# A change to a kernel

A Trainium2 kernel in raw Bass. Each change is traced through the code before it is run; then its result is given, and at the end why.

## The inputs

From the reference program:

~~~python
kernel_name = 'mk_conv_seq_d4_conv_nchw16_r2_0ba20d'
~~~

The reference program's inputs, by name, type and shape:

~~~text
x: float32 [1, 16, 64, 64]
L0_conv_style: float32 [1, 16, 64, 64]
L1_conv_pn_g: float32 [1024]
L1_conv_pn_b: float32 [1024]
L1_conv_Wqk_p: float32 [1024, 2048]
L1_conv_Wv_p: float32 [1024, 1024]
L1_conv_conv_p_w: float32 [128, 1, 3, 3]
L1_conv_conv_p_b: float32 [128]
L1_conv_Wout_p: float32 [1024, 1024]
L1_conv_pln_g: float32 [1024]
L1_conv_pln_b: float32 [1024]
L1_conv_Wqk_w: float32 [1024, 2048]
L1_conv_wn_g: float32 [16384]
L1_conv_wn_b: float32 [16384]
L1_conv_Wv_w: float32 [16384, 1024]
L1_conv_conv_w_w: float32 [128, 1, 3, 3]
L1_conv_conv_w_b: float32 [128]
L1_conv_Wout_w: float32 [1024, 16384]
L2_conv_w1: float32 [16, 16, 3, 3]
L2_conv_b1: float32 [16]
L2_conv_w2: float32 [16, 16, 3, 3]
L2_conv_b2: float32 [16]
L3_conv_pn_g: float32 [1024]
L3_conv_pn_b: float32 [1024]
L3_conv_Wqk_p: float32 [1024, 2048]
L3_conv_Wv_p: float32 [1024, 1024]
L3_conv_conv_p_w: float32 [128, 1, 3, 3]
L3_conv_conv_p_b: float32 [128]
L3_conv_Wout_p: float32 [1024, 1024]
L3_conv_pln_g: float32 [1024]
L3_conv_pln_b: float32 [1024]
L3_conv_Wqk_w: float32 [1024, 2048]
L3_conv_wn_g: float32 [16384]
L3_conv_wn_b: float32 [16384]
L3_conv_Wv_w: float32 [16384, 1024]
L3_conv_conv_w_w: float32 [128, 1, 3, 3]
L3_conv_conv_w_b: float32 [128]
L3_conv_Wout_w: float32 [1024, 16384]
~~~

## The kernel

This version passes the check below. Parts that the changes do not touch are left out, as marked.

~~~python
from contextlib import ExitStack
import numpy as np
import concourse.bass as bass
from concourse import mybir
F32 = mybir.dt.float32
ALU = mybir.AluOpType
ACT = mybir.ActivationFunctionType
AX = mybir.AxisListType
P = 128
C, IMG = 16, 64
HEADS = 8
XM = P // C
NX8 = IMG // XM
WIN = 32
NWIN = (IMG // WIN) ** 2
TOK = (IMG // XM) ** 2
PD = XM * XM * C
KT = PD // P
WD = WIN * WIN * C
SLOT = 2048
QUARTER = 4
HALF = 8
TURN = 2 * HALF
BANK = 512
EPS = 1e-5
SCALE = float(P) ** -0.5
OFF = -1e30
N_QKP, N_VP, N_QKW, N_OUTP = PD * 2 * PD // (P * SLOT), PD * PD // (P * SLOT), PD * 2 * PD // (P * SLOT), PD * PD // (P * SLOT)
N_VW, N_OUTW = WD * PD // (P * SLOT), PD * WD // (P * SLOT)
S_QKP = 0
S_VP = S_QKP + N_QKP
S_QKW = S_VP + N_VP
S_OUTP = S_QKW + N_QKW
S_VW = S_OUTP + N_OUTP
S_OUTW = S_VW + N_VW
PER_LAYER = S_OUTW + N_OUTW
TURNS = N_VW // TURN
GROUP = PD // P
N_HALVES = (TURN + N_VW + N_OUTW) // HALF
assert TURNS * TURN == N_VW == N_OUTW and HALF == GROUP and S_VW == TURN + 2 * QUARTER
WIDE = 384
LAST_PIECES = ((0, WIDE, 0, 4), (0, WIDE, 4, 6), (0, WIDE, 6, 8), (WIDE, BANK, 0, 4), (WIDE, BANK, 4, 7), (WIDE, BANK, 7, 8))
def piece_at(n):
    at = sum(4 * (c1 - c0) * (h1 - h0) for c0, c1, h0, h1 in LAST_PIECES[:n])
    c0, c1, h0, h1 = LAST_PIECES[n]
    return at, at + 4 * (c1 - c0) * (h1 - h0)
assert piece_at(len(LAST_PIECES) - 1)[1] == HALF * SLOT
CONST = {}
_at = 0
for _name, _n in (("blur", IMG), ("pool", 32), ("mask_p", TOK), ("band", 3 * XM), ("edge", 2),
                  ("mask_w", 32), ("spread", P), ("repeat", P)):
    CONST[_name] = (_at, _n)
    _at += _n
N_CONST = _at
C_LOW = CONST["mask_w"][0]
LOW = 32
V_WNG, V_WNB, V_PNG, V_PNB, V_PLG, V_PLB, V_CPB, V_CWB, V_CPW, V_CWW = 0, 128, 256, 264, 272, 280, 288, 289, 290, 299
N_VEC = 308
N_L2 = 2 * 9 * C + 2
N_TABLE = 2 * N_VEC + C_LOW
N_LOW = N_CONST - C_LOW + N_L2
def constants():
    c = np.zeros((P, N_CONST), np.float32)
    def put(name, a):
        c[:a.shape[0], CONST[name][0]:CONST[name][0] + a.shape[1]] = a
    p = np.arange(P)
    g = np.exp(-0.5 * ((np.arange(13) - 6.0) / 2.0) ** 2)
    g /= g.sum()
    blur = np.zeros((IMG, IMG))
    for y in range(IMG):
        for k in range(13):
            s = abs(y + k - 6)
            blur[y, 2 * (IMG - 1) - s if s >= IMG else s] += g[k]
    put("blur", np.concatenate([blur.T, blur.T]))
    put("pool", np.equal.outer(p // 64 * C + p % C, np.arange(32)) / 16.0)
    t = np.arange(TOK)
    win, place = t // 32 * 2 + t // 4 % 2, t // 8 % 4 * 4 + t % 4
    put("mask_p", np.where(np.equal.outer(np.tile(win, 2), win), 0.0, OFF))
    q = np.arange(32)
    put("mask_w", np.where(np.equal.outer(q // 4, q // 4), 0.0, OFF))
    put("spread", np.tile(np.equal.outer(q, place // 2 * 4 + win), (1, 2)))
# ... lines 82 to 85 left out
def build(nc, images, table_in, low_in, ends, halves, last, out, windows_last):
    with ExitStack() as ctx:
        def sb(name, *shape):
            return ctx.enter_context(nc.sbuf_tensor(name, list(shape), F32))
        def sem(name):
            return ctx.enter_context(nc.semaphore(name))
# ... lines 92 to 98 left out
        area = [sb(f"area{i}", P, 512) for i in range(10)]
# ... lines 100 to 105 left out
        py = sb("py", P, 16, NX8)
# ... lines 107 to 122 left out
        wv_rows = sb("wv_rows", 32, P)
        wf_t = sb("wf_t", P, HEADS, 32)
        zeros = sb("zeros", P, P)
        warm = sb("warm", P, 2)
        ident = sb("ident", P, P)[:, :]
        ones = sb("ones", P, P)[:, :]
        bank = [ctx.enter_context(nc.psum_tensor(f"bank{i}", [P, BANK], F32)) for i in range(8)]
        def cc(name, rows=P):
            a, n = CONST[name]
            if a >= C_LOW:
                return low[0:rows, a - C_LOW:a - C_LOW + n]
            return table[0:rows, 2 * N_VEC + a:2 * N_VEC + a + n]
# ... lines 135 to 138 left out
        pixels = image[:, 1:IMG + 1, 1:NX8 + 1]
        residual = area[9][:, :].rearrange("p (s j w) -> p s j w", s=4, w=32)
        def a3(i, n):
            return area[i][:, :].rearrange("p (a b) -> p a b", b=n)
# ... lines 143 to 146 left out
        slots_used = sem("slots_used")
        last_landed = [sem(f"last_landed{n}") for n in range(len(LAST_PIECES))]
        wide_ready, narrow_ready, wide_copied = sem("wide_ready"), sem("narrow_ready"), sem("wide_copied")
        last_stored = sem("last_stored")
        pads_zeroed = sem("pads_zeroed")
        ident_built = sem("ident_built")
# ... lines 153 to 158 left out
        residual_ready = sem("residual_ready")
        rows_turned, rows_copied, rows_stored = sem("rows_turned"), sem("rows_copied"), sem("rows_stored")
        last_copied = sem("last_copied")
        (image_ready, sums, py_ready, pool_ready, pooled_copied, pool_sums, centered, centered_pl, sq_ready, sqw_ready, sqp_ready,
         var_sums, var_ready, std_ready, gained, gained_w, fl_ready, pln_ready, xwn_ready, q_copied,
# ... lines 164 to 180 left out
        l0_part = front[:, C * IMG:2 * C * IMG].rearrange("p (s n) -> p s n", s=2)
        l0_blur = front[:, 2 * C * IMG:2 * C * IMG + 4 * BANK].rearrange("p (s n) -> p s n", s=2)
        out_rows = extra[0:IMG, 0:2 * BANK]
        def slot_of(s):
            if s < QUARTER or S_VW - QUARTER <= s < S_VW:
                return extra[:, s % QUARTER * SLOT:(s % QUARTER + 1) * SLOT]
            at = (s - (QUARTER if s < S_VW else S_VW)) % TURN * SLOT
            return ring[:, at:at + SLOT]
        def used(L, s):
            return L * PER_LAYER + s
        def added(L, g=0):
            return L * (2 + 2 * TURNS) + 2 + g
        LAST = WIN - 4
        block = ctx.enter_context(nc.Block())
        @block.sync
        def _(sp):
            sp.dma_start(l0_in[:, :, :], images).then_inc(images_landed, 16)
            sp.dma_start(table[:, :], table_in).then_inc(table_landed, 16)
            def load_end(L, n):
                sp.dma_start(extra[:, :], ends[2 * L + n]).then_inc(extra_landed, 16)
            def load_half(L, t, b, lo=0, hi=HALF):
                sp.dma_start(ring[:, (b * HALF + lo) * SLOT:(b * HALF + hi) * SLOT],
                             halves[t * 2 + (L * N_HALVES + 2 + b)][:, lo * SLOT:hi * SLOT]).then_inc(half_landed[b], 16)
            for L in range(2):
                load_end(L, 0)
                if L == 0:
                    sp.dma_start(low[:, :], low_in).then_inc(low_landed, 16)
                if L:
                    sp.wait_ge(slots_used, used(L, -HALF))
                load_half(L, -1, 0)
                if L:
                    sp.wait_ge(slots_used, used(L, 0))
                else:
                    sp.wait_ge(image_turned, 1)
                load_half(L, -1, 1)
                sp.wait_ge(slots_used, used(L, QUARTER))
                load_end(L, 1)
                sp.wait_ge(slots_used, used(L, 2 * QUARTER))
                load_half(L, 0, 0, 0, QUARTER)
                sp.wait_ge(slots_used, used(L, 3 * QUARTER))
                load_half(L, 0, 0, QUARTER, HALF)
                sp.wait_ge(slots_used, used(L, 5 * QUARTER))
                load_half(L, 0, 1)
                with sp.Fori(1, 2 * TURNS - L) as t:
                    for b in range(2):
                        sp.wait_ge(slots_used, t * TURN + (used(L, S_VW) + b * HALF - HALF))
                        load_half(L, t, b)
            t = 2 * TURNS - 1
            sp.wait_ge(slots_used, used(1, S_VW) + t * TURN - HALF)
            load_half(1, t, 0)
            for n, landed in enumerate(last_landed):
                lo, hi = piece_at(n)
                sp.wait_ge(slots_used, used(1, S_VW) + t * TURN - HALF + (hi + SLOT - 1) // SLOT)
                sp.dma_start(ring[:, HALF * SLOT + lo:HALF * SLOT + hi], last[:, lo:hi]).then_inc(landed, 16)
            sp.wait_ge(rows_copied, 2)
            for wy in range(2):
                sp.dma_start(out[wy], out_rows[wy * WIN:wy * WIN + LAST, :]).then_inc(rows_stored, 16)
            sp.wait_ge(wide_copied, 1)
            sp.dma_start(windows_last[:, 0:WIDE], area[5][:, 0:WIDE]).then_inc(rows_stored, 16)
            sp.wait_ge(last_copied, 1)
            sp.dma_start(windows_last[:, WIDE:BANK], area[5][:, WIDE:BANK]).then_inc(last_stored, 16)
            sp.wait_ge(last_stored, 16)
            sp.wait_ge(rows_stored, 16 * 3)
        @block.tensor
        def _(pe):
            mm = nc.tensor.matmul
            def turn(dst, src, rows=P):
                return mm(dst, src, ident[0:rows, 0:rows], start=True, stop=True, is_transpose=True)
            def half_there(L, t, b):
                fills = (N_HALVES // 2 + 1, N_HALVES // 2)[b]
                before = 1 if t is None else (3, 2)[b]
                pe.wait_ge(half_landed[b], (0 if t is None else t) * 16 + 16 * (L * fills + before))
            def first_there(L, s):
                if s in (0, S_VW - QUARTER):
                    pe.wait_ge(extra_landed, 16 * (2 * L + (2 if s else 1)))
                elif s in (QUARTER, QUARTER + HALF):
                    half_there(L, None, s // HALF)
            pe.wait_ge(blur_y_built, 1)
            pe.wait_ge(images_landed, 16)
            for pair in range(8):
                m = mm(bank[pair // 4][:, pair % 4 * P:pair % 4 * P + P], l0_in[:, 2 * pair:2 * pair + 2, :].rearrange("p c x -> p (c x)"),
                       blur_y, start=True, stop=True)
            m.then_inc(blurred_y, 1)
            pe.wait_ge(squared, 1)
            for pair in range(8):
                m = mm(bank[2 + pair // 4][:, pair % 4 * P:pair % 4 * P + P], l0_sq[:, 2 * pair:2 * pair + 2, :].rearrange("p c x -> p (c x)"),
                       blur_y, start=True, stop=True)
            m.then_inc(blurred_y2, 1)
            pe.wait_ge(blur_x_built, 1)
            for sq, img, dst in ((0, 0, 5), (1, 0, 7), (0, 1, 6), (1, 1, 0)):
                pe.wait_ge(blur_copied, 1)
                if sq:
                    pe.wait_ge(blur2_copied, 2)
                for pair in range(8):
                    for xh in range(2):
                        m = mm(bank[dst][xh * 64:xh * 64 + 64, pair * 64:pair * 64 + 64],
                               l0_blur[:, sq, pair * P + img * 64:pair * P + img * 64 + 64], blur_x[:, xh, :], start=True, stop=True)
                m.then_inc(field_ready, 1)
            pe.wait_ge(ident_built, 2)
            for xh in range(2):
                m = mm(bank[4][xh * 64:xh * 64 + 64, :], ident[0:IMG, 0:IMG],
                       l0_in[0:IMG].rearrange("p c (a h b) -> p c a h b", h=2, b=4)[:, :, :, xh, :], start=True, stop=True)
            m.then_inc(field_ready, 1)
            pe.wait_ge(l0_done, 1)
            for x8 in range(NX8):
                for xh in range(2):
                    m = mm(bank[4][xh * 64:xh * 64 + 64, x8 * 64:x8 * 64 + 64], l0_blur[:, 1, x8 * 64:x8 * 64 + 64], ident[:, xh * 64:xh * 64 + 64],
                           start=True, stop=True)
            m.then_inc(image_turned, 1)
            pe.wait_ge(pads_zeroed, 1)
            pe.wait_ge(low_landed, 16)
            mm(bank[7][:, 0:N_L2], cc("repeat", C), l2[:, :], start=True, stop=True).then_inc(l2_repeated, 1)
            with pe.Fori(0, 2) as L:
                pe.wait_ge(image_ready, L + 1)
                mm(bank[0][:, :], ones, pixels, start=True, stop=True).then_inc(sums, 1)
                pe.wait_ge(py_ready, L + 1)
                pe.wait_ge(table_landed, 16)
                for q in range(4):
                    m = mm(bank[3][32 * q:32 * q + 32, 0:32], cc("pool"), py[:, :, :].rearrange("p y (w q) -> p q y w", q=4)[:, q],
                           start=True, stop=True)
                m.then_inc(pool_ready, 1)
                pe.wait_ge(sq_ready, L + 1)
                mm(bank[0][:, :], ones, area[1][:, :], start=True, stop=True).then_inc(var_sums, 1)
                pe.wait_ge(pooled_copied, L + 1)
                mm(bank[2][:, 0:32], ones, pooled[:, :, :, :].rearrange("p a b c -> p (a b c)"), start=True, stop=True).then_inc(pool_sums, 1)
                pe.wait_ge(sqw_ready, L + 1)
                mm(bank[1][:, :], ones, area[3][:, :], start=True, stop=True).then_inc(var_sums, 1)
                pe.wait_ge(sqp_ready, L + 1)
                mm(bank[3][:, 128:160], ones, pooled_q[:, :, :].rearrange("p a b -> p (a b)"), start=True, stop=True).then_inc(var_sums, 1)
                fl = a3(0, TOK)
                pe.wait_ge(fl_ready, L + 1)
# ... lines 312 to 326 left out
                def qk_of_windows(lo, hi):
                    for s in range(lo, hi):
                        first_there(L, s)
                        w = slot_of(s)
                        for j in range(4):
                            m = mm(bank[7][32 * j:32 * j + 32, :], pooled_n[:, s - S_QKW, :], w[:, j * BANK:(j + 1) * BANK],
                                   start=(s == S_QKW), stop=(s == S_OUTP - 1))
                        m.then_inc(slots_used, 1)
                    return m
# ... lines 336 to 345 left out
                for h in range(HEADS):
                    m = mm(bank[3][h // 4 * 64:h // 4 * 64 + 64, h % 4 * 64:h % 4 * 64 + 64], a3(7, TOK)[:, h, :], a3(8, TOK)[:, h, :],
                           start=True, stop=True)
                m.then_inc(scores_ready, 1)
                qk_of_windows(S_QKW + 3, S_OUTP)
# ... lines 351 to 358 left out
                pe.wait_ge(pt_copied, L + 1)
                for h in range(HEADS):
                    b, h2, hh, a = h % 2, h // 2, h // 4, h % 4 // 2
                    m = mm(bank[5 + b][:, h2 * 64:h2 * 64 + 64], area[6][b * 64:b * 64 + 64, h2 * P:h2 * P + P],
                           area[7][b * 64:b * 64 + 64, a * P + hh * 64:a * P + hh * 64 + 64], start=True, stop=True)
                m.then_inc(attn_ready, 1)
                pe.wait_ge(wqkt_copied, L + 1)
                mm(bank[3][0:32, 256:288], wqk_t[:, 0, :], wqk_t[:, 1, :], start=True, stop=True).then_inc(wscores_ready, 1)
                pe.wait_ge(pf_ready, L + 1)
                for s in range(S_OUTP, S_VW):
                    first_there(L, s)
                    w = slot_of(s).rearrange("p (t f n) -> p t f n", t=2, f=2)
                    for t in range(2):
                        h = 2 * (s - S_OUTP) + t
                        for f in range(2):
                            m = mm(bank[4][f * 64:f * 64 + 64, :], a3(8, TOK)[:, h, :], w[:, t, f], start=(h == 0), stop=(h == HEADS - 1))
                    m.then_inc(slots_used, 1)
                pe.wait_ge(nds_ready, L + 1)
                mm(bank[3][:, 320:321], cc("spread", 32), wstat[:, 4:5], start=True, stop=True)
                turn(bank[3][0:32, 288:320], ww[:, 2, :], rows=32).then_inc(nds_turned, 1)
                mm(bank[0][:, :], zeros[:, :], area[9][:, :], start=True, stop=False)
                with pe.Fori(0, TURNS) as i:
                    for k in range(TURN):
# ... lines 382 to 385 left out
                        for j in range(4):
                            at = k % 8 * 8 + j // 2 * 4
                            m = mm(bank[0][32 * j:32 * j + 4, :], stage[:, k // 8, at:at + 4], w[:, j], start=False, stop=False)
                        m.then_inc(slots_used, 1)
                mm(bank[0][:, :], zeros[:, :], area[9][:, :], start=False, stop=True).then_inc(wv_ready, 1)
                pe.wait_ge(outp_scaled, L + 1)
                for s8 in range(4):
                    m = turn(bank[5][:, s8 * P:s8 * P + P], area[5][:, s8 * P:s8 * P + P])
                m.then_inc(outp_turned, 1)
                pe.wait_ge(wv_copied, L + 1)
# ... lines 396 to 400 left out
                pe.wait_ge(wvr_copied, L + 1)
                mm(bank[2][:, P:P + 32], wv_rows[:, :], nds_t[:, :], start=True, stop=True).then_inc(wattn_ready, 1)
                def group(L, i, g):
                    for h in range(GROUP):
                        if h == 0 and g == 0:
                            pe.wait_ge(wf_ready, L + 1)
                        if h == 0:
                            half_there(L, i + TURNS, g)
                        w = slot_of(S_OUTW + g * GROUP + h).rearrange("p (j n) -> p j n", j=4)
                        for j in range(4):
                            m = mm(bank[6 + g][32 * j:32 * j + 32, :], wf_t[:, h, :], w[:, j],
                                   start=(h == 0), stop=(h == GROUP - 1))
                        m.then_inc(slots_used, 1)
                    return m
                def turn_group(copied, g):
                    pe.wait_ge(group_copied, copied)
                    for s8 in range(4):
                        m = turn(bank[4 + g][:, s8 * P:s8 * P + P], area[4 + g][:, s8 * P:s8 * P + P])
                    m.then_inc(group_turned, 1)
                with pe.Fori(0, TURNS - L) as i:
                    for g in range(2):
                        group(L, i, g)
                        turn_group(i * 2 + (2 * TURNS * L + g + 1), g)
                with pe.If(L < 1):
                    def conv(n, src, dst):
                        def rows(dy, dx8):
                            return src[:, dy:dy + IMG, 1 + dx8:1 + dx8 + NX8]
                        mm(dst[:, :], taps[:, n, 0, :], rows(0, 0), start=True, stop=False)
                        for dy in range(3):
                            mm(dst[0:32, :], taps_edge[:, n, dy, 0, :], rows(dy, -1), start=False, stop=False)
                            mm(dst[96:128, :], taps_edge[:, n, dy, 1, :], rows(dy, 1), start=False, stop=False)
                        mm(dst[:, :], taps[:, n, 1, :], rows(1, 0), start=False, stop=False)
                        return mm(dst[:, :], taps[:, n, 2, :], rows(2, 0), start=False, stop=True)
                    pe.wait_ge(taps_built, 1)
                    pe.wait_ge(group_added, added(0, 2 * TURNS))
                    conv(0, image, bank[0]).then_inc(conv1_ready, 1)
                    pe.wait_ge(hidden_ready, 1)
                    conv(1, hidden, bank[1]).then_inc(conv2_ready, 1)
            def last_piece(n):
                c0, c1, h0, h1 = LAST_PIECES[n]
                lo, hi = piece_at(n)
                pe.wait_ge(last_landed[n], 16)
                w = ring[:, HALF * SLOT + lo:HALF * SLOT + hi].rearrange("p (h j n) -> p h j n", j=4, n=c1 - c0)
                for h in range(h0, h1):
                    for j in range(4):
                        dst = bank[6][32 * j:32 * j + 32, 0:c1 - c0] if c0 else bank[7][32 * j:32 * j + 32, c0:c1]
                        m = mm(dst, wf_t[:, h, :], w[:, h - h0, j], start=(h == 0 and c0 == 0), stop=(h == HEADS - 1))
                return m
            group(1, TURNS - 1, 0)
            last_piece(0)
            turn_group(4 * TURNS - 1, 0)
            last_piece(1)
            pe.wait_ge(group_added, added(1, 2 * TURNS - 1))
            for x8 in range(NX8):
                m = turn(bank[x8 // 4][0:IMG, x8 % 4 * P:x8 % 4 * P + P], pixels[:, :, x8])
                if x8 % 4 == 3:
                    m.then_inc(rows_turned, 1)
            pe.wait_ge(residual_ready, 1)
            for s8 in range(4):
                for j in range(4):
                    if s8 < 3:
                        mm(bank[7][32 * j:32 * j + 32, s8 * P:s8 * P + P], residual[:, s8, j, :], ident, start=False, stop=False)
                    else:
                        mm(bank[6][32 * j:32 * j + 32, 0:P], residual[:, s8, j, :], ident, start=True, stop=False)
            last_piece(2).then_inc(wide_ready, 1)
            last_piece(3)
            last_piece(4)
            last_piece(5).then_inc(narrow_ready, 1)
        @block.scalar
        def _(act):
            sc = nc.scalar
            act.wait_ge(table_landed, 16)
            act.wait_ge(blurs_zeroed, 1)
            for i in range(2):
                half = slice(i * IMG, i * IMG + IMG)
                m = sc.copy(blur_x[half, :, i * 32:i * 32 + 32].rearrange("p h (a b) -> p h a b", b=4),
                            cc("blur")[half].rearrange("p (a h b) -> p h a b", h=2, b=4))
            m.then_inc(blur_x_built, 1)
            act.wait_ge(pads_zeroed, 1)
            sc.activation(warm[:, 0:1], zeros[:, 0:1], ACT.Sqrt)
            act.wait_ge(blurred_y, 1)
            for i in range(2):
                m = sc.copy(l0_blur[:, 0, i * BANK:(i + 1) * BANK], bank[i][:, :])
            m.then_inc(blur_copied, 1)
            act.wait_ge(blurred_y2, 1)
            sc.copy(l0_blur[:, 1, 0:BANK], bank[2][:, :]).then_inc(blur2_copied, 1)
            for i in range(2):
                act.wait_ge(field_ready, 2 * i + 1)
                sc.activation(l0_part[:, i], bank[5 + i][:, :], ACT.Square).then_inc(mean_sq, 1)
            for i in range(2):
                act.wait_ge(l0_var, i + 1)
                sc.activation(l0_part[:, i], l0_part[:, i], ACT.Sqrt).then_inc(l0_std, 1)
            for L in range(2):
                act.wait_ge(centered, 2 * L + 1)
                sc.activation(area[1][:, :], area[0][:, :], ACT.Square).then_inc(sq_ready, 1)
                act.wait_ge(centered, 2 * L + 2)
                sc.activation(area[3][:, :], area[2][:, :], ACT.Square).then_inc(sqw_ready, 1)
                act.wait_ge(centered_pl, L + 1)
                sc.activation(pooled_q[:, :, :], pooled_c[:, :, :], ACT.Square).then_inc(sqp_ready, 1)
                for i, cols in enumerate((slice(0, TOK), slice(TOK, TOK + 8))):
                    act.wait_ge(var_ready, 2 * L + i + 1)
                    sc.activation(stats[:, 2, cols], stats[:, 1, cols], ACT.Sqrt).then_inc(std_ready, 1)
                if L == 0:
                    act.wait_ge(l2_repeated, 1)
                    sc.copy(l2_rep[:, :], bank[7][:, 0:N_L2]).then_inc(l2_rep_copied, 1)
                sc.activation(warm[:, 1:2], zeros[:, 0:1], ACT.Exp)
                act.wait_ge(slots_used, used(L, S_VP))
                sc.copy(area[4][:, :], bank[4][:, :]).then_inc(q_copied, 1)
                act.wait_ge(slots_used, used(L, S_QKW))
                sc.copy(area[6][:, :], bank[6][:, :]).then_inc(v_copied, 1)
                act.wait_ge(qkv_turned, 3 * L + 1)
                act.wait_ge(xwn_ready, L + 1)
                sc.copy(area[7][:, :], bank[0][:, :]).then_inc(qt_copied, 1)
                act.wait_ge(sub_ready, L + 1)
                sc.activation(area[4][:, 0:256], area[4][:, 0:256], ACT.Exp).then_inc(exp_ready, 1)
                act.wait_ge(slots_used, used(L, S_OUTP))
                sc.copy(area[5][:, :], bank[7][:, :]).then_inc(wqk_copied, 1)
                act.wait_ge(probs_turned, L + 1)
                sc.copy(area[7][:, 0:256], bank[4][:, 0:256]).then_inc(pt_copied, 1)
                act.wait_ge(wsub_ready, L + 1)
                sc.activation(ww[:, 0, :], ww[:, 0, :], ACT.Exp).then_inc(wexp_ready, 1)
                sc.activation(warm[:, 0:1], zeros[:, 0:1], ACT.Sqrt)
                with act.Fori(0, TURNS) as i:
                    for half in range(2):
                        act.wait_ge(slots_used, i * TURN + (used(L, S_VW) + 8 * half - 8))
                        sc.copy(stage[:, half, :], area[2][:, bass.ds(i * 128 + 64 * half, 64)]).then_inc(staged, 1)
                act.wait_ge(wv_ready, L + 1)
                act.wait_ge(probs_turned, L + 1)
                sc.copy(area[4][:, :], bank[0][:, :]).then_inc(wv_copied, 1)
                act.wait_ge(wv_turned, L + 1)
                act.wait_ge(outp_turned, L + 1)
                def copy_group(i, g):
                    act.wait_ge(slots_used, i * TURN + used(L, S_OUTW + GROUP * (g + 1)))
                    act.wait_ge(group_added, i * 2 + added(L, g - 1))
                    sc.copy(area[4 + g][:, :], bank[6 + g][:, :]).then_inc(group_copied, 1)
                with act.Fori(0, TURNS - L) as i:
                    for g in range(2):
                        copy_group(i, g)
                if L == 0:
                    act.wait_ge(conv1_ready, 1)
                    sc.activation(hidden[:, 1:IMG + 1, 1:NX8 + 1], bank[0][:, :].rearrange("p (y x) -> p y x", x=NX8), ACT.Relu,
                                  bias=l2_rep[:, N_L2 - 2:N_L2 - 1]).then_inc(hidden_ready, 1)
            copy_group(TURNS - 1, 0)
            act.wait_ge(rows_turned, 2)
            sc.copy(out_rows[:, BANK:2 * BANK], bank[1][0:IMG, :]).then_inc(rows_copied, 1)
            act.wait_ge(wide_ready, 1)
            sc.copy(area[5][:, 0:WIDE], bank[7][:, 0:WIDE]).then_inc(wide_copied, 1)
        @block.gpsimd
        def _(pool):
            g = nc.gpsimd
            g.memset(ones, 1.0).then_inc(ident_built, 1)
            pool.wait_ge(ident_built, 1)
            g.affine_select(ident, ones, [[1, P]], ALU.is_equal, 0.0, base=0, channel_multiplier=-1).then_inc(ident_built, 1)
            for buf in (image, hidden, v_pad, wv_pad, pooled_n, wf_t, taps_edge, zeros, area[9], conv_p, conv_w):
                shape = buf[tuple(slice(None) for _ in buf.shape)]
                m = g.memset(shape, 0.0)
            m.then_inc(pads_zeroed, 1)
            for L in range(2):
                vv = vec[:, L, :]
                pool.wait_ge(table_landed, 16)
                pool.wait_ge(centered, 2 * L + 1)
                if L:
                    pool.wait_ge(wv_ready, L)
                g.tensor_tensor(a3(8, TOK), a3(0, TOK), vv[:, V_PNG:V_PNG + 8].unsqueeze(2).to_broadcast([P, 8, TOK]), ALU.mult).then_inc(gained, 1)
                pool.wait_ge(centered, 2 * L + 2)
                g.tensor_tensor(a3(7, NWIN), a3(2, NWIN), vv[:, V_WNG:V_WNG + P].unsqueeze(2).to_broadcast([P, P, NWIN]), ALU.mult).then_inc(gained_w, 1)
        @block.vector
        def _(dve):
            v = nc.vector
            steps = [0]
            def then(ins):
                steps[0] += 1
                ins.then_inc(dve_step, 1)
                dve.wait_ge(dve_step, steps[0])
            v.memset(blurs[:, :], 0.0).then_inc(blurs_zeroed, 1)
            dve.wait_ge(table_landed, 16)
            dve.wait_ge(blurs_zeroed, 1)
            for i in range(2):
                half = slice(i * IMG, i * IMG + IMG)
                m = v.tensor_copy(blur_y[half, half], cc("blur")[half])
            m.then_inc(blur_y_built, 1)
            dve.wait_ge(images_landed, 16)
            v.tensor_tensor(l0_sq[:, :, :], l0_in[:, :, :], l0_in[:, :, :], ALU.mult).then_inc(squared, 1)
            dve.wait_ge(blurred_y2, 1)
            v.tensor_copy(l0_blur[:, 1, BANK:2 * BANK], bank[3][:, :]).then_inc(blur2_copied, 1)
            mean_c = area[6][:, :]
            dve.wait_ge(mean_sq, 1)
            then(v.tensor_copy(mean_c, bank[5][:, :]))
            for i, (sq, fields) in enumerate(((7, 2), (0, 4))):
                dve.wait_ge(field_ready, fields)
                dve.wait_ge(mean_sq, i + 1)
                then(v.tensor_tensor(l0_part[:, i], bank[sq][:, :], l0_part[:, i], ALU.subtract))
                v.tensor_scalar(l0_part[:, i], l0_part[:, i], 0.0, None, ALU.max).then_inc(l0_var, 1)
                if i == 0:
                    dve.wait_ge(l0_std, 1)
                    then(v.tensor_scalar(l0_part[:, 0], l0_part[:, 0], EPS, None, ALU.add))
                    then(v.reciprocal(l0_part[:, 0], l0_part[:, 0]))
            work = l0_blur[:, 0, 0:BANK]
            dve.wait_ge(field_ready, 5)
            then(v.tensor_tensor(work, bank[4][:, :], mean_c, ALU.subtract))
            then(v.tensor_tensor(work, work, l0_part[:, 0], ALU.mult))
            dve.wait_ge(l0_std, 2)
            then(v.scalar_tensor_tensor(work, l0_part[:, 1], EPS, work, ALU.add, ALU.mult))
            v.tensor_tensor(l0_blur[:, 1, 0:BANK].rearrange("p (x8 xl c) -> p c x8 xl", xl=4, c=C),
                            work.rearrange("p (c x8 xl) -> p c x8 xl", c=C, xl=4),
                            bank[6][:, :].rearrange("p (c x8 xl) -> p c x8 xl", c=C, xl=4), ALU.add).then_inc(l0_done, 1)
# ... lines 607 to 609 left out
            def build_taps():
# ... lines 611 to 613 left out
                for n in range(2):
                    w = l2_rep[:, n * 9 * C:(n + 1) * 9 * C].rearrange("p (y x c) -> p y x c", y=3, x=3)
                    for dx in range(3):
                        dst = taps[:, n] if dx == 0 else tap_tmp
                        for dy in range(3):
                            m = v.tensor_tensor(dst[:, dy, :].rearrange("p (x c) -> p x c", c=C), w[:, dy, dx, :].unsqueeze(1).to_broadcast([P, XM, C]),
                                                band[:, dx, :].unsqueeze(2).to_broadcast([P, XM, C]), ALU.mult)
                        then(m)
# ... lines 622 to 627 left out
            def softmax(L, x, part, subtracted, exp_done, shape, meanwhile=None):
                def wide(i):
                    return part[i].unsqueeze(len(shape) - 1).to_broadcast(shape) if len(shape) == 3 else part[i].to_broadcast(shape)
                then(v.tensor_reduce(part[0], x, AX.X, ALU.max))
                v.tensor_tensor(x, x, wide(0), ALU.subtract).then_inc(subtracted, 1)
                if meanwhile:
                    meanwhile()
                dve.wait_ge(exp_done, L + 1)
                then(v.tensor_reduce(part[1], x, AX.X, ALU.add))
                then(v.reciprocal(part[2], part[1]))
                return v.tensor_tensor(x, x, wide(2), ALU.mult)
            for L in range(2):
# ... lines 640 to 643 left out
                mean, rstd = stats[:, 0, :], stats[:, 3, :]
                patch, win, pool = slice(0, TOK), slice(TOK, TOK + 4), slice(TOK + 4, TOK + 8)
                then(v.tensor_reduce(mean[:, patch].rearrange("p (y x) -> p y x", x=8), bank[0][:, :].rearrange("p (y i x) -> p y x i", i=8, x=8), AX.X, ALU.add))
                then(v.tensor_scalar(mean[:, patch], mean[:, patch], 1.0 / PD, None, ALU.mult))
# ... lines 648 to 661 left out
                dve.wait_ge(pool_sums, L + 1)
                then(v.tensor_reduce(mean[:, pool].rearrange("p (y x) -> p y x", x=2), bank[2][:, 0:32].rearrange("p (y h x) -> p y x h", h=8, x=2), AX.X, ALU.add))
                then(v.tensor_scalar(mean[:, pool], mean[:, pool], 1.0 / PD, None, ALU.mult))
                v.tensor_tensor(pooled_c[:, :, :].rearrange("p h (y x) -> p y h x", x=2), pooled[:, :, :, :],
                                mean[:, pool].rearrange("p (y x) -> p y x", x=2).unsqueeze(2).to_broadcast([P, 2, 8, 2]), ALU.subtract).then_inc(centered_pl, 1)
                dve.wait_ge(var_sums, 3 * L + 1)
                then(v.tensor_reduce(stats[:, 1, patch], bank[0][:, :].rearrange("p (i t) -> p t i", t=TOK), AX.X, ALU.add))
# ... lines 669 to 677 left out
                v.tensor_scalar(stats[:, 1, win], stats[:, 1, win], 1.0 / WD, EPS, ALU.mult, ALU.add)
                v.tensor_scalar(stats[:, 1, pool], stats[:, 1, pool], 1.0 / PD, EPS, ALU.mult, ALU.add).then_inc(var_ready, 1)
                dve.wait_ge(std_ready, 2 * L + 2)
                then(v.reciprocal(rstd[:, TOK:TOK + 8], stats[:, 2, TOK:TOK + 8]))
# ... lines 682 to 701 left out
                def conv_taps(lo, hi):
                    for n in range(lo, hi):
                        tap = taps9[n]
                        at = (2 + tap // 3 - 1) * 5 + tap % 3 - 1
                        src = flat[:, at:at + 159 * 5].rearrange("p (a b) -> p a b", b=5)[:, :, 0:4]
                        wt = vv[:, V_CPW + tap:V_CPW + tap + 1]
                        if n == 0:
                            then(v.tensor_scalar(conv_p[:, 0:159, 0:4], src, wt, vv[:, V_CPB:V_CPB + 1], ALU.mult, ALU.add))
                        else:
                            then(v.scalar_tensor_tensor(conv_p[:, 0:159, 0:4], src, wt, conv_p[:, 0:159, 0:4], ALU.mult, ALU.add))
                conv_taps(0, 3)
# ... lines 713 to 736 left out
                then(softmax(L, ww[:, 0, :], [wstat[:, n:n + 1] for n in range(3)], wsub_ready, wexp_ready, [32, 32]))
                i32 = ident[0:32, 0:32]
                then(v.tensor_tensor(ww[:, 3, :], ww[:, 0, :], i32, ALU.mult))
                then(v.tensor_reduce(wstat[:, 3:4], ww[:, 3, :], AX.X, ALU.add))
# ... lines 741 to 762 left out
                for n, tap in enumerate(taps9):
# ... lines 764 to 766 left out
                    if n == 0:
                        then(v.tensor_scalar(conv_w[:, 0:23, 0:2], src, wt, vv[:, V_CWB:V_CWB + 1], ALU.mult, ALU.add))
                    else:
                        then(v.scalar_tensor_tensor(conv_w[:, 0:23, 0:2], src, wt, conv_w[:, 0:23, 0:2], ALU.mult, ALU.add))
                dve.wait_ge(wattn_ready, L + 1)
                v.tensor_tensor(wf_t[:, :, 0:4].rearrange("p h (y x) -> p h y x", x=2), bank[2][:, P:P + 32].rearrange("p (h y x) -> p h y x", y=2, x=2),
                                conv_w[:, :, :].rearrange("p (h y) x -> p h y x", y=3)[:, :, 0:2, 0:2], ALU.add).then_inc(wf_ready, 1)
                dve.wait_ge(outp_turned, L + 1)
# ... lines 775 to 777 left out
                    for wx in range(2):
                        m = v.tensor_tensor(rows[:, f, wx], part[:, f, wx], rows[:, f, wx], ALU.add)
                    m.then_inc(group_added, 1)
                dve.wait_ge(group_added, added(L))
                def add_group(i, g):
                    dve.wait_ge(group_turned, i * 2 + (2 * TURNS * L + g + 1))
                    grp = bank[4 + g][:, :].rearrange("p (s j w) -> p w j s", s=4, w=32)
                    for wy in range(2):
                        y = 1 + wy * WIN + 4 * g
                        rows = bass.ds(i * 8 + y, 4) if not isinstance(i, int) else slice(i * 8 + y, i * 8 + y + 4)
                        dst = image[:, rows, 1:1 + NX8].rearrange("p j (x s) -> p x j s", s=4)
                        m = v.tensor_tensor(dst, grp[:, 2 * wy:2 * wy + 2], dst, ALU.add)
                    m.then_inc(group_added, 1)
                if L == 1:
                    for wy in range(2):
                        y = wy * WIN + LAST
                        m = v.tensor_copy(residual.rearrange("p s j w -> p w j s")[:, 2 * wy:2 * wy + 2],
                                          pixels[:, y:y + 4, :].rearrange("p j (x s) -> p x j s", s=4))
                    m.then_inc(residual_ready, 1)
                with dve.Fori(0, TURNS - L) as i:
                    for g in range(2):
                        add_group(i, g)
                if L == 0:
                    dve.wait_ge(conv2_ready, 1)
                    v.scalar_tensor_tensor(pixels, bank[1][:, :].rearrange("p (y x) -> p y x", x=NX8), l2_rep[:, N_L2 - 1:N_L2], pixels,
                                           ALU.add, ALU.add).then_inc(image_ready, 1)
            add_group(TURNS - 1, 0)
            dve.wait_ge(rows_turned, 1)
            v.tensor_copy(out_rows[:, 0:BANK], bank[0][0:IMG, :]).then_inc(rows_copied, 1)
            dve.wait_ge(narrow_ready, 1)
            v.tensor_copy(area[5][:, WIDE:BANK], bank[6][:, 0:BANK - WIDE]).then_inc(last_copied, 1)
def in_tiles(w, tiles):
    return w.reshape(-1, tiles, P, w.shape[1]).transpose(0, 2, 1, 3).reshape(-1, P, tiles * w.shape[1])
def kernel(**inputs):
    import concourse.bacc as bacc
    from concourse.bass_utils import run_bass_kernel_spmd
    def arr(name):
        return np.ascontiguousarray(inputs[name])
    nc = bacc.Bacc("TRN2", target_bir_lowering=False, num_devices=1, dynamic_dma_scratch_size=256)
    arrays = {}
    def dram(name, a):
        arrays[name] = np.ascontiguousarray(a)
        return nc.dram_tensor(name, a.shape, mybir.dt.from_np(a.dtype), kind="ExternalInput").ap()
    columns, first, rest = [], [], []
    for n in ("L1_conv", "L3_conv"):
        v = {k: arr(f"{n}_{k}") for k in ("pn_g", "pn_b", "pln_g", "pln_b", "conv_p_b", "conv_w_b", "conv_p_w", "conv_w_w", "wn_g", "wn_b")}
        columns += [v[k].reshape(P, P).T for k in ("wn_g", "wn_b")]
        columns += [v[k].reshape(-1, P).T for k in ("pn_g", "pn_b", "pln_g", "pln_b", "conv_p_b", "conv_w_b")]
        columns += [v[k].reshape(P, 9) for k in ("conv_p_w", "conv_w_w")]
        slots = np.concatenate([in_tiles(arr(f"{n}_{k}"), SLOT // arr(f"{n}_{k}").shape[1]) for k in ("Wqk_p", "Wv_p", "Wqk_w", "Wout_p")])
        first += [slots[a:a + QUARTER].transpose(1, 0, 2).reshape(1, P, -1) for a in (0, S_VW - QUARTER)]
        rest += [slots[a:a + HALF].transpose(1, 0, 2).reshape(1, P, -1) for a in (QUARTER, QUARTER + HALF)]
        rest += [in_tiles(arr(f"{n}_Wv_w"), HALF * SLOT // PD)]
        out_w = arr(f"{n}_Wout_w")
        rest += [in_tiles(out_w[:, at:at + SLOT], HALF) for at in range(0, WD, SLOT)]
    tail = out_w[:, WD - SLOT:].reshape(HEADS, P, 4, BANK)
    last = dram("last", np.concatenate([tail[h0:h1, :, :, c0:c1].transpose(1, 0, 2, 3).reshape(P, -1) for c0, c1, h0, h1 in LAST_PIECES], 1))
    ends, halves = dram("ends", np.concatenate(first)), dram("halves", np.concatenate(rest)[:-1])
    l2w = np.concatenate([arr(f"L2_conv_{k}").transpose(1, 2, 3, 0).reshape(C, 9 * C) for k in ("w1", "w2")]
                         + [arr(f"L2_conv_{k}").reshape(C, 1) for k in ("b1", "b2")], 1)
    images = dram("images", np.concatenate([arr("x")[0], arr("L0_conv_style")[0]], 1).transpose(1, 0, 2))
    const = constants()
    table = dram("table_in", np.concatenate(columns + [const[:, :C_LOW]], 1))
    low = dram("low_in", np.concatenate([const[:LOW, C_LOW:], np.pad(l2w, ((0, LOW - C), (0, 0)))], 1))
    out = nc.dram_tensor("out", (2, WIN - 4, IMG * C), F32, kind="ExternalOutput").ap()
    windows_last = nc.dram_tensor("windows_last", (P, WIN * C), F32, kind="ExternalOutput").ap()
    build(nc, images, table, low, ends, halves, last, out, windows_last)
    r = run_bass_kernel_spmd(nc, [arrays], core_ids=[0]).results[0]
    last = r["windows_last"].reshape(4, 32, WIN * C)[:, 0:NWIN].reshape(4, 2, 2, WIN, C).transpose(1, 0, 2, 3, 4).reshape(2, 4, IMG, C)
    rows = np.concatenate([r["out"].reshape(2, WIN - 4, IMG, C), last], 1)
    return np.ascontiguousarray(rows.reshape(IMG, IMG, C).transpose(2, 0, 1))[None]
~~~

## The check

Each version is built for the chip and then run in the instruction-level simulator with its race detector on. The run must end, and the outputs must be finite and agree with the reference within bounds. A version can fail by a data race, a semaphore race, a deadlock, NaN or inf, wrong values, a read of memory that it has not written, or a refusal by the build. The simulator fills memory that was never written with NaN and refuses most reads of bytes that still belong to an earlier tile.

## Change 1, to the kernel above

~~~diff
--- before.py
+++ after.py
@@ -39,7 +39,8 @@
 N_HALVES = (TURN + N_VW + N_OUTW) // HALF
 assert TURNS * TURN == N_VW == N_OUTW and HALF == GROUP and S_VW == TURN + 2 * QUARTER
 WIDE = 384
-LAST_PIECES = ((0, WIDE, 0, 4), (0, WIDE, 4, 6), (0, WIDE, 6, 8), (WIDE, BANK, 0, 4), (WIDE, BANK, 4, 7), (WIDE, BANK, 7, 8))
+SPLIT = 4
+LAST_PIECES = ((0, BANK, 0, SPLIT), (0, WIDE, SPLIT, 6), (0, WIDE, 6, 8), (WIDE, BANK, SPLIT, 7), (WIDE, BANK, 7, 8))
 def piece_at(n):
     at = sum(4 * (c1 - c0) * (h1 - h0) for c0, c1, h0, h1 in LAST_PIECES[:n])
     c0, c1, h0, h1 = LAST_PIECES[n]
@@ -239,8 +240,6 @@
             sp.dma_start(windows_last[:, 0:WIDE], area[5][:, 0:WIDE]).then_inc(rows_stored, 16)
             sp.wait_ge(last_copied, 1)
             sp.dma_start(windows_last[:, WIDE:BANK], area[5][:, WIDE:BANK]).then_inc(last_stored, 16)
-            sp.wait_ge(last_stored, 16)
-            sp.wait_ge(rows_stored, 16 * 3)
         @block.tensor
         def _(pe):
             mm = nc.tensor.matmul
@@ -444,7 +443,7 @@
                 for h in range(h0, h1):
                     for j in range(4):
                         dst = bank[6][32 * j:32 * j + 32, 0:c1 - c0] if c0 else bank[7][32 * j:32 * j + 32, c0:c1]
-                        m = mm(dst, wf_t[:, h, :], w[:, h - h0, j], start=(h == 0 and c0 == 0), stop=(h == HEADS - 1))
+                        m = mm(dst, wf_t[:, h, :], w[:, h - h0, j], start=(h == (SPLIT if c0 else 0)), stop=(h == HEADS - 1))
                 return m
             group(1, TURNS - 1, 0)
             last_piece(0)
@@ -458,14 +457,10 @@
             pe.wait_ge(residual_ready, 1)
             for s8 in range(4):
                 for j in range(4):
-                    if s8 < 3:
-                        mm(bank[7][32 * j:32 * j + 32, s8 * P:s8 * P + P], residual[:, s8, j, :], ident, start=False, stop=False)
-                    else:
-                        mm(bank[6][32 * j:32 * j + 32, 0:P], residual[:, s8, j, :], ident, start=True, stop=False)
+                    mm(bank[7][32 * j:32 * j + 32, s8 * P:s8 * P + P], residual[:, s8, j, :], ident, start=False, stop=False)
             last_piece(2).then_inc(wide_ready, 1)
             last_piece(3)
-            last_piece(4)
-            last_piece(5).then_inc(narrow_ready, 1)
+            last_piece(4).then_inc(narrow_ready, 1)
         @block.scalar
         def _(act):
             sc = nc.scalar
@@ -544,7 +539,7 @@
             act.wait_ge(rows_turned, 2)
             sc.copy(out_rows[:, BANK:2 * BANK], bank[1][0:IMG, :]).then_inc(rows_copied, 1)
             act.wait_ge(wide_ready, 1)
-            sc.copy(area[5][:, 0:WIDE], bank[7][:, 0:WIDE]).then_inc(wide_copied, 1)
+            sc.copy(area[5][:, :], bank[7][:, :]).then_inc(wide_copied, 1)
         @block.gpsimd
         def _(pool):
             g = nc.gpsimd
@@ -564,6 +559,8 @@
                 g.tensor_tensor(a3(8, TOK), a3(0, TOK), vv[:, V_PNG:V_PNG + 8].unsqueeze(2).to_broadcast([P, 8, TOK]), ALU.mult).then_inc(gained, 1)
                 pool.wait_ge(centered, 2 * L + 2)
                 g.tensor_tensor(a3(7, NWIN), a3(2, NWIN), vv[:, V_WNG:V_WNG + P].unsqueeze(2).to_broadcast([P, P, NWIN]), ALU.mult).then_inc(gained_w, 1)
+            pool.wait_ge(rows_stored, 16 * 3)
+            pool.wait_ge(last_stored, 16)
         @block.vector
         def _(dve):
             v = nc.vector
@@ -805,7 +802,8 @@
             dve.wait_ge(rows_turned, 1)
             v.tensor_copy(out_rows[:, 0:BANK], bank[0][0:IMG, :]).then_inc(rows_copied, 1)
             dve.wait_ge(narrow_ready, 1)
-            v.tensor_copy(area[5][:, WIDE:BANK], bank[6][:, 0:BANK - WIDE]).then_inc(last_copied, 1)
+            dve.wait_ge(wide_copied, 1)
+            v.tensor_tensor(area[5][:, WIDE:BANK], bank[6][:, 0:BANK - WIDE], area[5][:, WIDE:BANK], ALU.add).then_inc(last_copied, 1)
 def in_tiles(w, tiles):
     return w.reshape(-1, tiles, P, w.shape[1]).transpose(0, 2, 1, 3).reshape(-1, P, tiles * w.shape[1])
 def kernel(**inputs):
~~~

### Trace

Step 1, the hunks in order.
- Constants: `SPLIT = 4`. `LAST_PIECES` goes from six entries to five; the first covers all 512 columns for heads 0 to 3. This touches `last_landed`, ring half 1, and the DRAM tensor `last`.
- Sync: the final waits on `last_stored` and `rows_stored` go away.
- `last_piece`: the `start` expression changes, on banks 6 and 7.
- Residual matmuls: all four `s8` blocks go to bank 7 with `start=False`. Only pieces 2, 3 and 4 follow, and `narrow_ready` moves to piece 4.
- Scalar: the last copy takes all 512 columns of bank 7 into `area[5]`.
- Gpsimd: it gains waits for `rows_stored` 48 and `last_stored` 16.
- Vector: it gains a wait on `wide_copied`, and the copy becomes an add of bank 6 and `area[5][:, 384:512]`.

Step 2, the piece table. The sizes are 4*512*4 = 8192, 4*384*2 = 3072, 3072 again, 4*128*3 = 1536 and 4*128*1 = 512. The offsets are 0, 8192, 11264, 14336 and 15872, ending at 16384 = 8*2048, so the assertion holds. Are all heads and columns covered once? Columns 0:384 get heads 0-3, 4-5 and 6-7. Columns 384:512 get heads 0-3, 4-6 and 7. Every pair appears exactly once.

Step 3, host packing. `tail[h0:h1, :, :, c0:c1].transpose(1, 0, 2, 3)` gives P, h, j, n. The kernel views `ring[...]` as `"p (h j n)"` with `n=c1 - c0`. For piece 0 that is 4*4*512 = 8192, which agrees. `in range(h0, h1)` indexes `h - h0`, so it stays inside the view.

Step 4, refill of ring half 1. Can a piece land over weights still in use? The wait adds `(hi + SLOT - 1) // SLOT`: 4 for 8192, 6 for 11264, 7 for 14336, 8 for 15872 and 8 for 16384. Each slot a piece touches was consumed before its DMA issues. Those counts come from turn t-1, which PE finishes in the loop before `group(1, TURNS - 1, 0)`, so nothing waits on itself. Each piece has its own semaphore and `pe.wait_ge(last_landed[n], 16)` waits for the full count. `last_piece(4)` is the last of five indices.

Step 5, is bank 7 free at piece 0? Its last ordinary group was g=1 of the last loop trip. `turn_group` there waited on `group_copied`, incremented by Scalar's copy out of bank 7. PE is past that wait before the tail starts, so widening the write to 512 columns meets no reader.

Step 6, written bits of bank 7. Piece 0 at h=0 has `start=(h == (SPLIT if c0 else 0))`, true with c0=0, once for each j. The j values are separate 32-partition quadrants, so no start clears another's bits. All 512 columns are overwritten and their bits set. Heads 1 to 3 add. Piece 1 has h=4,5 and c0=0, so start is false and it adds to 0:384. The residual blocks at 0:128, 128:256, 256:384 and 384:512 all find set bits and add. Piece 2 adds heads 6 and 7 to 0:384. Column 384 onward therefore ends as heads 0-3 plus the residual.

Step 7, bank 6. Piece 3 has c0=384 and starts at h=4, with start true for each j; columns 0:128 are overwritten. Heads 5 and 6 add, and piece 4 adds head 7 with stop. The residual's former `start=True` on bank 6 is gone, and this start replaces it. Who read bank 6 last? `copy_group(TURNS - 1, 0)`, and `turn_group(4 * TURNS - 1, 0)` waits for it: 2*TURNS + 2*(TURNS-1) + 1 = 4*TURNS-1. Piece 3 comes after that wait.

Step 8, the stop flag. Columns 384:512 of bank 7 now receive no matmul with `stop=True`: piece 0 ends at h=3, and the residual has `stop=False`. Piece 2's matmuls with stop at h=7 write 0:384 only. Does a read of them go wrong? The Trainium skill's PSUM page says `last_mm` behaves as 0x0, with no observable effect, and that a synchronised read of a partial sum is allowed. The values are thus complete at the read. The kernel's `mm(... zeros ... stop=True)` before `wv_ready` shows an author closing a group explicitly, so a simulator check on open groups would be the one exposure. No printed line shows such a check, and the same bank and quadrants do get a stop in piece 2. The semantics close this, with residual doubt.

Step 9, Scalar's wide copy. `act.wait_ge(wide_ready, 1)` is met by the last matmul of piece 2. Matmuls complete in program order, so piece 0, piece 1 and the residual are complete as well. After it PE writes only bank 6, so Scalar reading bank 7 meets no PE write in that bank. `area[5]` was last read by PE transposes for g=1, before `wide_ready` in PE order.

Step 10, Vector's add. `narrow_ready` orders it after piece 4, and `wide_copied` after Scalar's write of `area[5][:, 384:512]`. It has one PSUM input, one SBUF input and an SBUF fp32 output, all starting at partition 0: legal, with a single PSUM tensor input. The in-place operands have identical patterns of 128 columns. Its result is heads 4-7 plus heads 0-3 plus the residual, the full sum.

Step 11, stores. The first `windows_last` store reads `area[5][:, 0:384]` after `wide_copied`; Vector at that time writes 384:512, which is disjoint. The second store waits on `last_copied`. The two DRAM column ranges are also disjoint.

Step 12, the moved waits. Removed from sync: `last_stored` 16 and `rows_stored` 48. Who waits now? Gpsimd, after its L loop. `rows_stored` gets 16 from each of the two `out` stores and 16 from the wide store, total 48, so 48 means all three landed. `last_stored` gets 16 once. Gpsimd has no later work that others need, so the waits hold nobody up. Sync reaches all four stores without those waits, and the block still cannot end with stores outstanding. `wide_copied` is raised once and never cleared; two waiters at 1 do no harm.

Step 13, residual contents. `residual[:, s8, j, :]` is written under `residual_ready`, waited for before the matmuls. Block s8=3 formerly landed at bank 6 0:128, meaning output columns 384:512, the same place as now. Left-out lines do not bear on any of this.

Step 14, weighing. Coverage, written bits, bank reuse, ordering and completion waits all hold. The riskiest new access is Scalar's read of bank 7 columns 384:512, closed for order by `wide_ready` on piece 2 and for value by piece 0's start over the whole bank. The remaining doubt is a check on the missing stop. The forecast is that the version passes.

Verdict before the run: it passes the check (chance of passing: 84 in 100).

### Result

The version passed the check. It also gave the right result on a Trainium2 chip.

## Why change 1 passed

A near version failed with a data race:

~~~text
PsumBankConflict: PSUM bank conflict (core 0): PE WRITE(bank7) and the earlier Activation READ(bank7) both use PSUM bank 7, partitions 0-31, and nothing orders them: the earlier instruction is Activation instruction #75 and engine PE is only synchronized with Activation instructions through #73.
Prior Instruction I-1053 : ACT TensorCopy wait:S[wide_ready]>=1 out=[dt.float32@area5_set:[[512, 128], [1, 384]]] in=[dt.float32@bank7_set:[[512, 128], [1, 384]]]  update:S[wide_copied]++1
[cut]
~~~

From that version to this one:

~~~diff
--- before.py
+++ after.py
@@ -40,5 +40,6 @@
 assert TURNS * TURN == N_VW == N_OUTW and HALF == GROUP and S_VW == TURN + 2 * QUARTER
 WIDE = 384
-LAST_PIECES = ((0, BANK, 0, 4), (0, WIDE, 4, 6), (0, WIDE, 6, 8), (WIDE, BANK, 4, 7), (WIDE, BANK, 7, 8))
+SPLIT = 4
+LAST_PIECES = ((0, BANK, 0, SPLIT), (0, WIDE, SPLIT, 6), (0, WIDE, 6, 8), (WIDE, BANK, SPLIT, 7), (WIDE, BANK, 7, 8))
 def piece_at(n):
     at = sum(4 * (c1 - c0) * (h1 - h0) for c0, c1, h0, h1 in LAST_PIECES[:n])
@@ -442,5 +443,6 @@
                 for h in range(h0, h1):
                     for j in range(4):
-                        m = mm(bank[7][32 * j:32 * j + 32, c0:c1], wf_t[:, h, :], w[:, h - h0, j], start=(h == 0), stop=(h == HEADS - 1))
+                        dst = bank[6][32 * j:32 * j + 32, 0:c1 - c0] if c0 else bank[7][32 * j:32 * j + 32, c0:c1]
+                        m = mm(dst, wf_t[:, h, :], w[:, h - h0, j], start=(h == (SPLIT if c0 else 0)), stop=(h == HEADS - 1))
                 return m
             group(1, TURNS - 1, 0)
@@ -538,5 +540,5 @@
             sc.copy(out_rows[:, BANK:2 * BANK], bank[1][0:IMG, :]).then_inc(rows_copied, 1)
             act.wait_ge(wide_ready, 1)
-            sc.copy(area[5][:, 0:WIDE], bank[7][:, 0:WIDE]).then_inc(wide_copied, 1)
+            sc.copy(area[5][:, :], bank[7][:, :]).then_inc(wide_copied, 1)
         @block.gpsimd
         def _(pool):
@@ -801,5 +803,6 @@
             v.tensor_copy(out_rows[:, 0:BANK], bank[0][0:IMG, :]).then_inc(rows_copied, 1)
             dve.wait_ge(narrow_ready, 1)
-            v.tensor_copy(area[5][:, WIDE:BANK], bank[7][:, WIDE:BANK]).then_inc(last_copied, 1)
+            dve.wait_ge(wide_copied, 1)
+            v.tensor_tensor(area[5][:, WIDE:BANK], bank[6][:, 0:BANK - WIDE], area[5][:, WIDE:BANK], ALU.add).then_inc(last_copied, 1)
 def in_tiles(w, tiles):
     return w.reshape(-1, tiles, P, w.shape[1]).transpose(0, 2, 1, 3).reshape(-1, P, tiles * w.shape[1])
~~~

The weakest place is the end of the kernel, where Scalar reads bank 7 while PE is still adding the last heads of columns 384:512. `act.wait_ge(wide_ready, 1)` covers only PE work through piece 2. Pieces 3 and 4 come later and no semaphore holds them back until Scalar's copy is done.

The line that keeps this right is `dst = bank[6][32 * j:32 * j + 32, 0:c1 - c0] if c0 else bank[7][32 * j:32 * j + 32, c0:c1]`. It sends both narrow pieces to bank 6. `start=(h == (SPLIT if c0 else 0))` opens that sum at head 4, and Vector adds it to the half sum Scalar copied, after `wide_copied`.

The near version wrote `bank[7][32 * j:32 * j + 32, c0:c1]` for every piece. Its message names Scalar's copy of `bank7_set` columns 0:384, waiting on `wide_ready`, against a later PE write to bank 7, partitions 0-31. The write is not named; the first matmul of piece 3 (head 4, j=0) is likely. Disjoint columns did not help: the message and the Trainium skill's PSUM page both count a conflict by bank and partitions. The kernel before the change had the same protection, since its narrow pieces also went to bank 6.

The trace in hindsight. The forecast was right. Step 9 decided it: after `wide_ready` "PE writes only bank 6", so Scalar's read of bank 7 meets no PE write. Steps 6, 7 and 10 carry the split sum: heads 0 to 3 plus the residual in bank 7, heads 4 to 7 in bank 6, added once. Recounted, the piece ends are 8192, 11264, 14336, 15872 and 16384, and the slot counts 4, 6, 7, 8, 8. 

The doubt in step 8, whether columns 384:512 of bank 7 may be read when no matmul on those columns has `stop=True` but piece 2 has one in the same bank and quadrants, is settled for this kernel by the pass in the simulator and, separately, by the right result on the chip. No step leaned on left-out lines.

To carry over. When the last matmuls of a sum run on past the semaphore that releases another engine's read of part of it, check which PSUM bank and partitions they write: separate columns of one bank do not separate the engines, while a second bank does, if its first matmul starts the group and the partial sums are added afterwards.
